# Longer gather run-ahead before the first scatter-adds, table fills moved to the sync queue and paced per block, deeper rings and wider windows for the second scatter-add

A Trainium2 kernel in raw Bass, reviewed for correctness before it was run.

## The reference

~~~python
import numpy as np
import jax
import jax.numpy as jnp
def _softmax(x, axis=-1):
    return jax.nn.softmax(x, axis=axis)
def _gelu(x):
    return jax.nn.gelu(x, approximate=True)
def _silu(x):
    return jax.nn.silu(x)
def _sigmoid(x):
    return jax.nn.sigmoid(x)
def _layernorm(x, axis=-1, eps=1e-05):
    m = jnp.mean(x, axis=axis, keepdims=True)
    v = jnp.var(x, axis=axis, keepdims=True)
    return (x - m) / jnp.sqrt(v + eps)
def _scatter_add(tgt, idx, src, axis=0):
    return tgt.at[idx].add(src)
def _segment_sum(src, seg, n):
    return jax.ops.segment_sum(src, seg, n)
kernel_name = 'mk_gnn_preln_d2_gnn_r64_6a6c5a'
def setup_inputs(seed: int=0):
    np.random.seed(seed)
    _w = jnp.asarray
    def _rec_inputs():
        import jax
        import jax.numpy as jnp
        _gk = jax.random.key(seed)
        x = -0.0007083 + 1.001 * jax.random.normal(jax.random.fold_in(_gk, 1), (100000, 48), jnp.float32)
        src = jax.random.randint(jax.random.fold_in(_gk, 2), (25000,), 0, 100000, jnp.int32)
        dst = jnp.minimum((100000 * jax.random.uniform(jax.random.fold_in(_gk, 3), (25000,)) ** 2.0).astype(jnp.int32), 99999)
        _o = jnp.argsort(dst, stable=True)
        src = src[_o]
        dst = dst[_o]
        edge_attr_40 = jax.random.uniform(jax.random.fold_in(_gk, 13), (25000, 40), jnp.float32, 0.0, 1)
        edge_type_8 = jax.random.randint(jax.random.fold_in(_gk, 15), (25000,), 0, 8, jnp.int32)
        edge_weight = jax.random.uniform(jax.random.fold_in(_gk, 16), (25000,), jnp.float32, 0.0, 6.99999)
        edge_weight1 = jax.random.uniform(jax.random.fold_in(_gk, 17), (25000, 1), jnp.float32, 0.0, 1)
        node_type_119 = jax.random.randint(jax.random.fold_in(_gk, 18), (100000,), 0, 119, jnp.int32)
        node_vec = jax.random.uniform(jax.random.fold_in(_gk, 19), (100000,), jnp.float32, 0.0, 1.49999)
        return (x, src, dst, edge_attr_40, edge_type_8, edge_weight, edge_weight1, node_type_119, node_vec)
    x, src, dst, edge_attr_40, edge_type_8, edge_weight, edge_weight1, node_type_119, node_vec = _rec_inputs()
    def _L0_gnn_setup():
        import jax, jax.numpy as jnp
        import numpy as np
        CUTOFF = 6.0
        LN_EPS = 1e-05
        key = jax.random.key(seed)
        ks = jax.random.split(key, 16)
        N, E, H, R, NEL, G = (50000, 12500, 48, 40, 119, 32)
        inp = {'h': jax.random.normal(ks[0], (N, H), jnp.float32), 'edge_index': jax.random.randint(ks[1], (2, E), 0, N, jnp.int64), 'edge_attr': jax.random.uniform(ks[2], (E, R), jnp.float32), 'distances': jax.random.uniform(ks[3], (E,), jnp.float32) * 7.0, 'atom_z': jax.random.randint(ks[4], (N,), 0, NEL, jnp.int64), 'node_mult': jax.random.uniform(ks[5], (N,), jnp.float32) + 0.5, 'batch': jnp.zeros((N,), jnp.int64), 'W1': jax.random.normal(ks[6], (H, R), jnp.float32) / np.sqrt(R), 'b1': jax.random.normal(ks[7], (H,), jnp.float32) * 0.01, 'W2': jax.random.normal(ks[8], (H, H), jnp.float32) / np.sqrt(H), 'b2': jax.random.normal(ks[9], (H,), jnp.float32) * 0.01, 'emb': jax.random.normal(ks[10], (NEL, G), jnp.float32) * 0.01, 'adaptW': jax.random.normal(ks[11], (G, G), jnp.float32) * 0.01, 'gamma': jnp.ones((H,), jnp.float32), 'beta': jnp.zeros((H,), jnp.float32)}
        return inp
    _L0_gnn_all = _L0_gnn_setup()
    _L0_gnn_in = {k: v for k, v in _L0_gnn_all.items() if k in ('W1', 'b1', 'W2', 'b2', 'emb', 'adaptW', 'gamma', 'beta')}
    del _L0_gnn_all
    def _L1_gnn_setup():
        import jax, jax.numpy as jnp
        import numpy as np
        N_NODES = 50000
        N_EDGES = 25000
        IN_FEAT = 48
        OUT_FEAT = 48
        NUM_RELS = 8
        key = jax.random.key(seed)
        ks = jax.random.split(key, 9)
        s1 = float(np.sqrt(2.0) * np.sqrt(6.0 / (IN_FEAT + IN_FEAT)))
        s2 = float(np.sqrt(2.0) * np.sqrt(6.0 / (IN_FEAT + OUT_FEAT)))
        return {'inputs': jax.random.normal(ks[0], (N_NODES, IN_FEAT), dtype=jnp.float32), 'norm': jax.random.uniform(ks[1], (N_EDGES, 1), dtype=jnp.float32), 'weight1': jax.random.uniform(ks[2], (NUM_RELS, IN_FEAT, IN_FEAT), jnp.float32, -s1, s1), 'weight2': jax.random.uniform(ks[3], (NUM_RELS, IN_FEAT, OUT_FEAT), jnp.float32, -s2, s2), 'bias1': jax.random.normal(ks[4], (IN_FEAT,), dtype=jnp.float32) * 0.1, 'bias2': jax.random.normal(ks[5], (OUT_FEAT,), dtype=jnp.float32) * 0.1, 'src': jax.random.randint(ks[6], (N_EDGES,), 0, N_NODES, dtype=jnp.int64) if jax.config.jax_enable_x64 else jax.random.randint(ks[6], (N_EDGES,), 0, N_NODES).astype(jnp.int32), 'dst': jax.random.randint(ks[7], (N_EDGES,), 0, N_NODES).astype(jnp.int32), 'rel_type': jax.random.randint(ks[8], (N_EDGES,), 0, NUM_RELS).astype(jnp.int32)}
    _L1_gnn_all = _L1_gnn_setup()
    _L1_gnn_in = {k: v for k, v in _L1_gnn_all.items() if k in ('weight1', 'weight2', 'bias1', 'bias2')}
    del _L1_gnn_all
    return {'x': x, 'src': src, 'dst': dst, 'edge_attr_40': edge_attr_40, 'edge_type_8': edge_type_8, 'edge_weight': edge_weight, 'edge_weight1': edge_weight1, 'node_type_119': node_type_119, 'node_vec': node_vec, 'L0_gnn_W1': _L0_gnn_in['W1'], 'L0_gnn_b1': _L0_gnn_in['b1'], 'L0_gnn_W2': _L0_gnn_in['W2'], 'L0_gnn_b2': _L0_gnn_in['b2'], 'L0_gnn_emb': _L0_gnn_in['emb'], 'L0_gnn_adaptW': _L0_gnn_in['adaptW'], 'L0_gnn_gamma': _L0_gnn_in['gamma'], 'L0_gnn_beta': _L0_gnn_in['beta'], 'L1_gnn_weight1': _L1_gnn_in['weight1'], 'L1_gnn_weight2': _L1_gnn_in['weight2'], 'L1_gnn_bias1': _L1_gnn_in['bias1'], 'L1_gnn_bias2': _L1_gnn_in['bias2']}
def reference(x, src, dst, edge_attr_40, edge_type_8, edge_weight, edge_weight1, node_type_119, node_vec, L0_gnn_W1, L0_gnn_b1, L0_gnn_W2, L0_gnn_b2, L0_gnn_emb, L0_gnn_adaptW, L0_gnn_gamma, L0_gnn_beta, L1_gnn_weight1, L1_gnn_weight2, L1_gnn_bias1, L1_gnn_bias2):
    import jax
    import jax.numpy as jnp
    def _L0_gnn_ref(h, edge_index, edge_attr, distances, atom_z, node_mult, batch, W1, b1, W2, b2, emb, adaptW, gamma, beta):
        import jax, jax.numpy as jnp
        import numpy as np
        CUTOFF = 6.0
        LN_EPS = 1e-05
        src, dst = (edge_index[0], edge_index[1])
        N = h.shape[0]
        gate = jax.nn.silu(edge_attr @ W1.T + b1) @ W2.T + b2
        ei = emb[atom_z[src]]
        ej = emb[atom_z[dst]]
        adapt_logit = jnp.sum(ei * (ej @ adaptW.T), axis=-1, keepdims=True)
        gate = gate + adapt_logit
        cw = jnp.where(distances < CUTOFF, 0.5 * (jnp.cos(jnp.pi * distances / CUTOFF) + 1.0), 0.0)
        mj = node_mult[dst]
        msg = gate * h[dst] * (cw * mj)[:, None]
        agg = jax.ops.segment_sum(msg, src, num_segments=N)
        tot = jax.ops.segment_sum(mj, src, num_segments=N)
        agg = agg / jnp.clip(tot, 1e-08, None)[:, None]
        x = h + agg
        mu = jnp.mean(x, axis=-1, keepdims=True)
        var = jnp.mean(jnp.square(x - mu), axis=-1, keepdims=True)
        return (x - mu) / jnp.sqrt(var + LN_EPS) * gamma + beta
    def _L1_gnn_ref(inputs, norm, weight1, weight2, bias1, bias2, src, dst, rel_type):
        import jax, jax.numpy as jnp
        import numpy as np
        N_NODES = 50000
        N_EDGES = 25000
        IN_FEAT = 48
        OUT_FEAT = 48
        NUM_RELS = 8
        h1 = jax.nn.relu(jnp.einsum('ni,rij->nrj', inputs, weight1) + bias1)
        h2 = jnp.einsum('nrj,rjo->nro', h1, weight2)
        msg = h2[src, rel_type] * norm
        agg = jax.ops.segment_sum(msg, dst, num_segments=inputs.shape[0])
        return jax.nn.relu(agg + bias2)
    edge_index = jnp.stack([src, dst])
    batch0 = jnp.zeros((100000,), jnp.int32)
    h = jnp.maximum(_layernorm(x, axis=-1), 0.0)
    x = x + _L0_gnn_ref(h, edge_index, edge_attr_40, edge_weight, node_type_119, node_vec, batch0, L0_gnn_W1, L0_gnn_b1, L0_gnn_W2, L0_gnn_b2, L0_gnn_emb, L0_gnn_adaptW, L0_gnn_gamma, L0_gnn_beta)
    h = jnp.maximum(_layernorm(x, axis=-1), 0.0)
    x = x + _L1_gnn_ref(h, edge_weight1, L1_gnn_weight1, L1_gnn_weight2, L1_gnn_bias1, L1_gnn_bias2, src, dst, edge_type_8)
    return x
_drawn_inputs = setup_inputs
def setup_inputs(seed=0):
    import zlib
    import numpy as np
    out = dict(_drawn_inputs(seed))
    spreads = {'L0_gnn_gamma': (1.0, 0.2), 'L0_gnn_beta': (0.0, 0.1)}
    factors = {'node_vec': 64.0,
     'L0_gnn_b1': 56.771,
     'L0_gnn_b2': 38.141,
     'L0_gnn_emb': 64.0,
     'L0_gnn_adaptW': 64.0,
     'L1_gnn_bias1': 5.931}
    for name, (base, spread) in spreads.items():
        noise = np.random.default_rng([zlib.crc32(name.encode()), seed]).standard_normal(out[name].shape)
        drawn = base * np.exp(spread * noise) if base else spread * noise
        out[name] = jnp.asarray(drawn.astype(out[name].dtype))
    for name, factor in factors.items():
        out[name] = (out[name] * factor).astype(out[name].dtype)
    return out
~~~

## The kernel before

This version passed the check below.

Parts that the change does not touch are left out, as marked.

~~~python
from contextlib import ExitStack
import concourse.bass as bass
from concourse import mybir
import numpy as np
F32 = mybir.dt.float32
I32 = mybir.dt.int32
BF16 = mybir.dt.bfloat16
ALU = mybir.AluOpType
ACT = mybir.ActivationFunctionType
AX_X = mybir.AxisListType.X
P = 128
N = 100000
E = 25000
H = 48
RAD = 40
NREL = 8
NTYPE = 119
GEMB = 32
CUTOFF = 6.0
EPS = 1e-5
TILES = 4
BE = TILES * P
NBLOCK = -(-E // BE)
COLS = NBLOCK * TILES
NR = 16
NP = NBLOCK * P * NR
NT = NP + TILES * P
NULL = N
assert NULL < NP
TW = H + 2
AW = H + 1
XW = 2 * AW
G = TILES + NR
LO = 2 * P
NHI = NP // LO
assert NHI * LO == NP
CW1 = NREL * H
KC = CW1 // P
OFF = -1.0e30
HALF = 64
PC = NR * H
KEPT = PC + 2 * G
AHEAD = 24
ARRIVE = 8
LAG = 12
T2S = 3
FILLS = 14
RUN = 788
assert NT * XW % (FILLS * RUN) == 0
SLOTS = 4
POOL_SET = 14
CONSTS = 13
def window0(b):
    return 2 if b < NBLOCK - AHEAD else TILES
def window1(b):
    return 2 if b < NBLOCK - 6 else TILES
def place(t, w):
    return sum(P * (u % w + 1) for u in range(t))
WIN = max(place(TILES, 2), place(TILES, TILES))
def build(nc, table, both, xt_in_dram, types, edge_src, edge_dst, src_rows, dst_rows, edge_feat, dist, norm, rel,
          w1t, b1, w2b, embt, adaptt, gamma, beta, rw1, rb1, rw2, rb2, out):
    agg0 = nc.dram_tensor("agg0", [2 * NT, AW], F32).ap()
    agg1 = nc.dram_tensor("agg1", [NT, H], F32).ap()
    kept = nc.dram_tensor("kept", [NBLOCK, P, KEPT], F32).ap()
    x_mid = nc.dram_tensor("x_mid", [NBLOCK, P, PC], F32).ap()
    low = nc.dram_tensor("low", [NBLOCK, BE], BF16).ap()
    wide = agg0.rearrange("(n two) w -> n (two w)", two=2)
    wide_chunks = wide[0:NP, :].rearrange("(c p r) w -> c p (r w)", p=P, r=NR)
    fill_to = agg0.rearrange("n w -> (n w)").rearrange("(f p e) -> f p e", f=FILLS, e=RUN)
    fill_from = both.rearrange("n w -> (n w)").rearrange("(f p e) -> f p e", f=FILLS, e=RUN)
    agg1_chunks = agg1[0:NP, :].rearrange("(c p r) w -> c p (r w)", p=P, r=NR)
    out_chunks = out.rearrange("(c p r) w -> c p (r w)", p=P, r=NR)
    with ExitStack() as ctx:
        def sb(name, shape, dt=F32):
            return ctx.enter_context(nc.sbuf_tensor(name, shape, dt))
        def sem(name):
            return ctx.enter_context(nc.semaphore(name))
        def ring_of(make, n, name, *args):
            return [make(f"{name}_{s}", *args) for s in range(n)]
        def pair_of(make, name, *args):
            return ring_of(make, 2, name, *args)
        ident = sb("ident", [P, P])
        centre = sb("centre", [2 * H, 2 * H])
# ... lines 84 to 87 left out
        upto = sb("upto", [P, BE])
        bias_rows = sb("bias_rows", [P, NR, H])
        half_pi = sb("half_pi", [P, 1])
        eps = sb("eps", [P, 1])
# ... lines 92 to 149 left out
        turned = sb("turned", [P, TILES])
        gate_in = pair_of(sb, "gate_in", [HALF, BE])
        glog = sb("glog", [P, TILES, H])
        raw = sb("raw", [P, TILES, H])
        msum = sb("msum", [P, TILES])
        mmean = sb("mmean", [P, TILES])
        msg = pair_of(sb, "msg", [P, TILES, AW])
        t2 = ring_of(sb, T2S, "t2", [P, G, XW])
        kept_in = ring_of(sb, T2S, "kept_in", [P, TILES * H + KEPT])
        junk_l = t2[0][:, :, :].rearrange("p r w -> p (r w)")
        junk_q = t2[1][:, :, :].rearrange("p r w -> p (r w)")
# ... lines 161 to 179 left out
        ygam = sb("ygam", [P, G, H])
        x2 = pair_of(sb, "x2", [P, G, H])
        x2b = sb("x2b", [P, TILES, H])
        stat = sb("stat", [P, TILES])
        nmean = sb("nmean", [P, TILES])
        cen = sb("cen", [P, TILES, H])
        sq = sb("sq", [P, TILES, H])
        evar = sb("evar", [P, TILES])
        estd = sb("estd", [P, TILES])
        erstd = sb("erstd", [P, TILES])
        h2 = sb("h2", [P, TILES, HALF])
        h2_t = sb("h2_t", [P, BE // 2])
        hid1 = sb("hid1", [P, KC, 2, BE // 2])
        msg1_t = sb("msg1_t", [P, BE // 2])
        msg1 = sb("msg1", [P, TILES, H])
        ahead1 = sb("ahead1", [P, TILES])
        turned1 = sb("turned1", [P, TILES])
        once1 = pair_of(sb, "once1", [P, TILES], I32)
        sums1 = pair_of(sb, "sums1", [P, TILES, H])
        agg_last = [v[:, 0:NR, :].rearrange("p r h -> p (r h)") for v in (u, y, ysq, ynrm)]
        x_last = [v[:, 0:PC] for v in (kept_out[0], kept_out[1], xt[0], xt[1])]
        x_beta = [v[:, 0:NR, :] for v in x2]
        out_sb = [v[:, :, :].rearrange("p r h -> p (r h)") for v in (rl[0], rl[1], sqd[0], sqd[1])]
        def psum(name, shape):
            return ctx.enter_context(nc.psum_tensor(name, shape, F32))
        ps_t = psum("ps_t", [P, 512])
        ps_q = psum("ps_q", [P, 512])
        ps_m = psum("ps_m", [P, 512])
        ps_s = psum("ps_s", [P, 512])
        ps_k = pair_of(psum, "ps_k", [P, 2, 512])
        ps_c = ps_k[0]
        ps_l = [ps_k[1][:, a, 0:NHI] for a in range(2)]
        ps_h1 = ps_m[0:H, :]
        ps_gate = ps_s[:, BE // 2:BE // 2 + TILES * H]
        nodes_in = ring_of(sem, ARRIVE, "nodes_in")
        rows_in = pair_of(sem, "rows_in")
        feat_in = pair_of(sem, "feat_in")
        lows_in = pair_of(sem, "lows_in")
        xt_in = pair_of(sem, "xt_in")
        kept_stored = pair_of(sem, "kept_stored")
        chunk_in = ring_of(sem, T2S, "chunk_in")
        ends_in = ring_of(sem, T2S, "ends_in")
        kept_got = ring_of(sem, T2S, "kept_got")
        x_stored = pair_of(sem, "x_stored")
        last_in = ring_of(sem, SLOTS, "last_in")
        out_stored = ring_of(sem, SLOTS, "out_stored")
        names = ("idx_in consts_in types_in_done src_in_done rw1_in rb1_in wide_set agg1_set low_stored added0 added1 "
                 "pool_set vec_set act_set pe_set keys_set low_set "
                 "low_hot_done low_done zsel_done onehot_done turned_t_done onehot_t_done q_done logit_done "
                 "xsum_done xmean_done ec_done ecsq_done var_e_done var_d_done std_done es_done c_done rl_done sqd_done "
                 "rsum_done rmean_done pc_done same_done turned_done once_done coef_done rstd_done coef_r_done hdst_done "
                 "h1_done gate_in_done gate_done glog_done raw_done msum_done mmean_done msg_done weight_done sums_done "
                 "sums_copied "
                 "asum_done amean_done ac_done asq_done arl_done avar_done arsum_done armean_done astd_done aes_done apc_done "
                 "tot_done rtot_done ktot_done u_done y_done ysq_done yssq_done yvar_done ystd_done yrstd_done ynrm_done "
                 "ygam_done x2_done x2b_done stat_done nmean_done cen_done sq_done evar_done estd_done erstd_done rel_done "
                 "h2_done h2t_done h2t_copied k0_done k1_done k2_done relu0_done relu1_done relu2_done m1_done m1_copied "
                 "m1t_done msg1_done same1_done turned1_done once1_done sums1_done sums1_copied "
                 "x_beta_done out_done").split()
        S = {n: sem(n) for n in names}
# ... lines 240 to 242 left out
        def uses(b, slots):
            return b // slots + 1
        blk = ctx.enter_context(nc.Block())
        @blk.sync
        def _(sp):
# ... lines 248 to 258 left out
            def load_xt(c):
                need(sp, S["c_done"], c - 1)
                sp.dma_start(xt[c % 2][0:2 * H, :], xt_in_dram[c]).then_inc(xt_in[c % 2], 16)
            sp.dma_start(dst_all[:, :], edge_dst).then_inc(S["idx_in"], 16)
            sp.dma_start(src_in[:, :], src_rows).then_inc(S["src_in_done"], 16)
            sp.dma_start(src_all[:, :], edge_src).then_inc(S["idx_in"], 16)
# ... lines 265 to 284 left out
            load_feat(1)
            sp.wait_ge(S["low_stored"], 16)
            load_lows(0)
            load_lows(1)
            sp.wait_ge(S["pool_set"], POOL_SET + 6)
            for h in (0, HALF):
                sp.dma_start(rw1_sb[h:h + H, :], rw1).then_inc(S["rw1_in"], 16)
            sp.dma_start(rw2_sb[:, :, 0:H], rw2.rearrange("(k p) h -> p k h", p=P)).then_inc(S["rw1_in"], 16)
            for r in range(NREL):
                for h in (0, HALF):
                    sp.dma_start(rw1_sb[h + H + r:h + H + r + 1, r * H:(r + 1) * H],
                                 rb1.rearrange("(o n) -> o n", o=1)).then_inc(S["rb1_in"], 16)
            sp.wait_ge(S["vec_set"], 3)
            sp.dma_start(agg1[NP:NT, :].rearrange("(p r) w -> p (r w)", p=P),
                         bias_rows[:, 0:TILES, :].rearrange("p r w -> p (r w)")).then_inc(S["agg1_set"], 16)
            for b in range(NBLOCK):
                if b + 2 < NBLOCK:
                    load_lows(b + 2)
                    load_xt(b + 2)
                    load_rows(b + 2)
                    load_feat(b + 2)
                sp.dma_start(agg1_chunks[b], bias_rows[:, :, :].rearrange("p r w -> p (r w)")).then_inc(S["agg1_set"], 16)
                sp.wait_ge(S["std_done"], b + 1)
                sp.wait_ge(S["es_done"], b + 1)
                sp.wait_ge(S["pc_done"], b + 1)
                sp.dma_start(kept[b], kept_out[b % 2][:, :]).then_inc(kept_stored[b % 2], 16)
            sp.wait_ge(kept_stored[0], 16 * uses(NBLOCK - 1, 2))
            sp.wait_ge(kept_stored[1], 16 * uses(NBLOCK - 2, 2))
            sp.wait_ge(S["added0"], 16 * COLS)
            def load_chunk(b):
                s = b % T2S
                need(sp, S["x2_done"], b - T2S + 1)
                sp.dma_start(t2[s][:, TILES:G, :].rearrange("p r w -> p (r w)"), wide_chunks[b]).then_inc(chunk_in[s], 16)
                sp.dma_start(kept_in[s][:, TILES * H:TILES * H + KEPT], kept[b]).then_inc(kept_got[s], 16)
            def load_rows1(b):
                need(sp, S["same1_done"], b - 1)
                sp.dma_start(rows[b % 2][:, :], dst_rows[b:b + 1, :].to_broadcast([P, BE])).then_inc(rows_in[b % 2], 16)
# ... lines 322 to 333 left out
            sp.wait_ge(x_stored[1], 16 * uses(NBLOCK - 2, 2))
            sp.wait_ge(S["added1"], 16 * COLS)
            for b in range(NBLOCK):
                s = b % SLOTS
                need(sp, S["out_done"], b - SLOTS + 1)
                sp.dma_start(agg_last[s][:, :], agg1_chunks[b]).then_inc(last_in[s], 16)
                sp.dma_start(x_last[s][:, :], x_mid[b]).then_inc(last_in[s], 16)
            for s in range(SLOTS):
                sp.wait_ge(out_stored[s], 16 * ((NBLOCK - 1 - s) // SLOTS + 1))
        @blk.gpsimd
        def _(pool):
            def gather(b):
                need(pool, S["hdst_done"], b - AHEAD + 1)
                need(pool, S["weight_done"], b - AHEAD + 1)
                for t in range(TILES):
                    gather_tile(b, t)
            def gather_tile(b, t):
                s = b % AHEAD
                c = b * TILES + t
                if t == 0:
                    need(pool, nodes_in[b % ARRIVE], 16 * TILES * (b // ARRIVE))
                pool.indirect_dma_start(nodes[s][:, t, :], None, table,
                                        bass.IndirectOffsetOnAxis(ap=dst_all[:, c:c + 1], axis=0)).then_inc(nodes_in[b % ARRIVE], 16)
            nc.gpsimd.memset(ident[:, :], 0.0).then_inc(S["pool_set"], 1)
            nc.gpsimd.memset(upto[:, :], 1.0).then_inc(S["pool_set"], 1)
            nc.gpsimd.memset(centre[:, :], -1.0 / H).then_inc(S["pool_set"], 1)
            nc.gpsimd.iota(iota_lo[:, :], pattern=[[P, 2]], base=0, channel_multiplier=1,
                           allow_small_or_imprecise_dtypes=True).then_inc(S["pool_set"], 1)
            pool.wait_ge(S["idx_in"], 32)
            gather(0)
            nc.gpsimd.iota(iota_hi[:, :], pattern=[[1, NHI]], base=0, channel_multiplier=0,
# ... lines 365 to 377 left out
            nc.gpsimd.memset(rw1_sb[:, :], OFF).then_inc(S["pool_set"], 1)
            pool.wait_ge(S["pool_set"], POOL_SET)
            nc.gpsimd.affine_select(out=ident[:, :], in_=ident[:, :], compare_op=ALU.not_equal, fill=1.0, base=0,
                                    pattern=[[-1, P]], channel_multiplier=1).then_inc(S["pool_set"], 1)
            nc.gpsimd.affine_select(out=upto[:, BE - P:BE], in_=upto[:, BE - P:BE], compare_op=ALU.is_ge, fill=0.0,
                                    base=0, pattern=[[-1, P]], channel_multiplier=1).then_inc(S["pool_set"], 1)
            nc.gpsimd.affine_select(out=centre[:, 0:H], in_=centre[:, 0:H], compare_op=ALU.is_ge, fill=0.0, base=H - 1,
                                    pattern=[[0, H]], channel_multiplier=-1).then_inc(S["pool_set"], 1)
            nc.gpsimd.affine_select(out=centre[:, H:2 * H], in_=centre[:, H:2 * H], compare_op=ALU.is_ge, fill=0.0, base=-H,
                                    pattern=[[0, H]], channel_multiplier=1).then_inc(S["pool_set"], 1)
            nc.gpsimd.memset(rw2_sb[:, :, :], 0.0).then_inc(S["pool_set"], 1)
            nc.gpsimd.memset(h2[:, :, :], 0.0).then_inc(S["pool_set"], 1)
            def add0(b, t):
                c = b * TILES + t
                if t % window0(b) == 0:
                    need(pool, S["added0"], 16 * c)
                pool.indirect_dma_start(agg0, bass.IndirectOffsetOnAxis(ap=once[b % LAG][:, t:t + 1], axis=0),
                                        sums[b % LAG][:, t, :], None, compute_op=ALU.add).then_inc(S["added0"], 16)
            for b in range(1, AHEAD):
                gather(b)
            pool.wait_ge(S["wide_set"], 16 * FILLS)
            for b in range(NBLOCK):
                pool.wait_ge(S["once_done"], b + 1)
                pool.wait_ge(S["sums_copied"], b + 1)
                add0(b, 0)
                add0(b, 1)
                if b + AHEAD < NBLOCK:
                    pool.wait_ge(S["hdst_done"], b + 1)
                    pool.wait_ge(S["weight_done"], b + 1)
                    gather_tile(b + AHEAD, 0)
                    gather_tile(b + AHEAD, 1)
                add0(b, 2)
                add0(b, 3)
                if b + AHEAD < NBLOCK:
                    gather_tile(b + AHEAD, 2)
                    gather_tile(b + AHEAD, 3)
            pool.wait_ge(S["added0"], 16 * COLS)
            def gather_wide(b, t):
                c = b * TILES + t
                if t == 0:
                    need(pool, S["x2_done"], b - T2S + 1)
                pool.indirect_dma_start(t2[b % T2S][:, t, :], None, wide,
                                        bass.IndirectOffsetOnAxis(ap=src_all[:, c:c + 1], axis=0)).then_inc(ends_in[b % T2S], 16)
            def add1(b, t):
                c = b * TILES + t
                if t == 0:
                    pool.wait_ge(S["once1_done"], b + 1)
                    pool.wait_ge(S["sums1_copied"], b + 1)
                if t % window1(b) == 0:
                    need(pool, S["added1"], 16 * c)
                pool.indirect_dma_start(agg1, bass.IndirectOffsetOnAxis(ap=once1[b % 2][:, t:t + 1], axis=0),
                                        sums1[b % 2][:, t, :], None, compute_op=ALU.add).then_inc(S["added1"], 16)
            lead = 6
            for b in range(lead):
                for t in range(TILES):
                    gather_wide(b, t)
            pool.wait_ge(S["agg1_set"], 16 * (NBLOCK + 1))
            for b in range(NBLOCK):
                add1(b, 0)
                add1(b, 1)
                if b + lead < NBLOCK:
                    gather_wide(b + lead, 0)
                    gather_wide(b + lead, 1)
                add1(b, 2)
                add1(b, 3)
                if b + lead < NBLOCK:
                    gather_wide(b + lead, 2)
                    gather_wide(b + lead, 3)
            pool.wait_ge(S["added1"], 16 * COLS)
        @blk.tensor
        def _(pe):
            mm = nc.tensor.matmul
            pe.wait_ge(S["consts_in"], 16 * CONSTS)
            mm(ps_t[0:GEMB, 0:NTYPE], adaptt_sb[:, :], embt_sb[:, :], start=True, stop=True).then_inc(S["pe_set"], 1)
            pe.wait_ge(S["vec_set"], 1)
            mm(ps_q[0:NTYPE, 0:NTYPE], ada[:, :], embt_sb[:, :], start=True, stop=True).then_inc(S["pe_set"], 1)
            pe.wait_ge(S["pool_set"], POOL_SET + 6)
            pe.wait_ge(S["vec_set"], 4)
            def centred(c):
                need(pe, xt_in[c % 2], 16 * uses(c, 2))
                need(pe, S["rl_done"], c)
                need(pe, S["sqd_done"], c)
                for q in range(NR // 2):
# ... lines 461 to 474 left out
            def sums_within(w, width, kept_same, m):
                for t in range(TILES):
                    a = t - t % w
                    for v in range(t, a + w):
                        at = place(v, w) + (t - a) * P
                        last = mm(ps_s[:, t * width:(t + 1) * width], kept_same[:, at:at + P], m[:, v, :],
                                  start=(v == t), stop=(v == a + w - 1))
                return last
            def sums0(b):
                pe.wait_ge(S["msg_done"], b + 1)
                pe.wait_ge(S["weight_done"], b + 1)
                pe.wait_ge(S["same_done"], b + 1)
                need(pe, S["sums_copied"], b)
# ... lines 488 to 524 left out
            for b in range(2, NBLOCK + 3):
# ... lines 526 to 553 left out
                if f >= 0:
                    pe.wait_ge(S["same1_done"], f + 1)
                    pe.wait_ge(S["msg1_done"], f + 1)
                    need(pe, S["sums1_copied"], f)
                    sums_within(window1(f), H, same[f % 2], msg1).then_inc(S["sums1_done"], 1)
                if e < NBLOCK:
                    need(pe, S["m1_copied"], e)
                    for k in range(KC):
                        pe.wait_ge(S[f"relu{k}_done"], e + 1)
                        for h in range(2):
                            last = mm(ps_m[HALF * h:HALF * (h + 1), 0:BE // 2], rw2_sb[:, k, :], hid1[:, k, h, :],
                                      start=(k == 0), stop=(k == KC - 1))
                    last.then_inc(S["m1_done"], 1)
        @blk.scalar
        def _(act):
            A = nc.scalar.activation
            for f in range(FILLS):
                act.dma_start(fill_to[f], fill_from[f]).then_inc(S["wide_set"], 16)
            act.wait_ge(S["pool_set"], POOL_SET)
            act.wait_ge(S["vec_set"], 5)
            A(cw_b[:, :], cw_a[:, :], ACT.Sin, bias=half_pi[:, :], scale=-float(np.pi) / CUTOFF).then_inc(S["act_set"], 1)
            act.wait_ge(S["consts_in"], 16 * CONSTS)
            def hidden(c):
                s = c % 2
                act.wait_ge(S["c_done"], c + 1)
                need(act, S["pc_done"], c - 1)
                need(act, S["var_d_done"], c - 1)
                A(sqd[s][:, :, :].rearrange("p (h r) f -> p h (r f)", h=2), ps_c[:, :, 0:NR // 2 * H], ACT.Square).then_inc(S["sqd_done"], 1)
                A(rl[s][:, :, :].rearrange("p (h r) f -> p h (r f)", h=2), ps_c[:, :, 0:NR // 2 * H], ACT.Relu).then_inc(S["rl_done"], 1)
            def gate_hidden(b):
                act.wait_ge(S["h1_done"], b + 1)
                need(act, S["gate_done"], b - 1)
                A(gate_in[b % 2][0:H, :], ps_h1, ACT.Silu, bias=b1_sb[0:H, :], scale=1.0).then_inc(S["gate_in_done"], 1)
            def sums0_copy(b):
                act.wait_ge(S["sums_done"], b + 1)
                need(act, S["added0"], 16 * TILES * (b - LAG + 1))
                nc.scalar.copy(sums[b % LAG][:, :, :].rearrange("p t w -> p (t w)"), ps_s[:, 0:TILES * AW]).then_inc(S["sums_copied"], 1)
            gate_hidden(0)
            hidden(0)
            for b in range(NBLOCK):
                act.wait_ge(nodes_in[b % ARRIVE], 16 * TILES * uses(b, ARRIVE))
                need(act, S["sums_done"], b - 1)
                nc.scalar.copy(msg[b % 2][:, :, H:AW], nodes[b % AHEAD][:, :, H:H + 1]).then_inc(S["weight_done"], 1)
                act.wait_ge(S["ec_done"], b + 1)
                need(act, S["var_e_done"], b)
                A(ecsq[:, :, :], ec[:, :, :], ACT.Square).then_inc(S["ecsq_done"], 1)
                act.wait_ge(S["turned_t_done"], b + 1)
                need(act, S["q_done"], b)
                nc.scalar.copy(onehot_t[:, :], ps_t[0:NTYPE, :]).then_inc(S["onehot_t_done"], 1)
                if b > 0:
                    sums0_copy(b - 1)
# ... lines 605 to 612 left out
            for b in range(-1, NBLOCK + 3):
                a, e, f = b + 1, b - 1, b - 2
                g = b - 3
                if 0 <= f < NBLOCK:
                    act.wait_ge(S["h2t_done"], f + 1)
                    need(act, S["k2_done"], f)
                    nc.scalar.copy(h2_t[:, :], ps_t[:, 0:BE // 2]).then_inc(S["h2t_copied"], 1)
                if 0 <= g:
                    act.wait_ge(S["m1t_done"], g + 1)
# ... lines 622 to 636 left out
                if 0 <= e < NBLOCK:
                    act.wait_ge(S["cen_done"], e + 1)
                    need(act, S["evar_done"], e)
                    A(sq[:, :, :], cen[:, :, :], ACT.Square).then_inc(S["sq_done"], 1)
                if 0 <= f < NBLOCK:
                    act.wait_ge(S["k1_done"], f + 1)
                    A(hid1[:, 1, :, :], ps_k[1][:, :, 0:BE // 2], ACT.Relu).then_inc(S["relu1_done"], 1)
                    act.wait_ge(S["k2_done"], f + 1)
                    A(hid1[:, 2, :, :], ps_k[0][:, :, 0:BE // 2], ACT.Relu).then_inc(S["relu2_done"], 1)
                if 0 <= b < NBLOCK:
                    act.wait_ge(S["y_done"], b + 1)
                    need(act, S["yssq_done"], b)
                    A(ysq[:, :, :], y[:, :, :], ACT.Square).then_inc(S["ysq_done"], 1)
                if 0 <= g:
                    act.wait_ge(S["sums1_done"], g + 1)
                    need(act, S["added1"], 16 * TILES * (g - 1))
                    nc.scalar.copy(sums1[g % 2][:, :, :].rearrange("p t w -> p (t w)"), ps_s[:, 0:TILES * H]).then_inc(S["sums1_copied"], 1)
                if a < NBLOCK:
                    act.wait_ge(S["avar_done"], a + 1)
                    need(act, kept_got[a % T2S], 16 * uses(a, T2S))
                    A(kept_in[a % T2S][:, TILES * H + PC:TILES * H + PC + TILES], avar[:, :], ACT.Sqrt, bias=eps[:, :],
                      scale=1.0 / H).then_inc(S["astd_done"], 1)
                if 0 <= e < NBLOCK:
                    act.wait_ge(S["evar_done"], e + 1)
                    need(act, S["erstd_done"], e)
                    A(estd[:, :], evar[:, :], ACT.Sqrt, bias=eps[:, :], scale=1.0 / H).then_inc(S["estd_done"], 1)
                if 0 <= b < NBLOCK:
                    act.wait_ge(S["yvar_done"], b + 1)
                    need(act, S["yrstd_done"], b)
                    A(ystd[:, :], yvar[:, :], ACT.Sqrt).then_inc(S["ystd_done"], 1)
                if 0 <= f < NBLOCK:
                    act.wait_ge(S["m1_done"], f + 1)
                    need(act, S["m1t_done"], f)
                    nc.scalar.copy(msg1_t[:, :], ps_m[:, 0:BE // 2]).then_inc(S["m1_copied"], 1)
            for b in range(NBLOCK):
                s = b % SLOTS
# ... lines 673 to 675 left out
        def _(dve):
            V = nc.vector
            def cols(a, n):
                return a.unsqueeze(2).to_broadcast([P, a.shape[1], n])
            def each(a, n):
                return a.unsqueeze(1).to_broadcast([P, n, a.shape[1]])
            dve.wait_ge(S["src_in_done"], 16)
            V.tensor_scalar(low_int[:, :], src_in[:, :], LO - 1, None, ALU.bitwise_and).then_inc(S["low_set"], 1)
            dve.wait_ge(S["low_set"], 1)
            V.tensor_copy(low_sb[:, :], low_int[:, :]).then_inc(S["low_set"], 1)
            dve.wait_ge(S["types_in_done"], 16)
            V.tensor_copy(types_lo[:, :, :].rearrange("p k n -> p (k n)"), types_in[:, :])
            dve.wait_ge(S["idx_in"], 32)
            V.tensor_scalar(hi_int[:, :], src_all[:, :], 8, None, ALU.logical_shift_right).then_inc(S["keys_set"], 1)
            V.tensor_scalar(key_all[:, :], src_all[:, :], 2.0, 1.0, ALU.mult, ALU.add).then_inc(S["keys_set"], 1)
            dve.wait_ge(S["keys_set"], 2)
            V.tensor_copy(hi_all[:, :], hi_int[:, :]).then_inc(S["keys_set"], 1)
            dve.wait_ge(S["pool_set"], POOL_SET)
            V.tensor_tensor(turn0_all[:, :], turn0_all[:, :], key_all[:, :], ALU.subtract).then_inc(S["keys_set"], 1)
            V.tensor_tensor(turn1_all[:, :], turn1_all[:, :], dst_all[:, :], ALU.subtract).then_inc(S["keys_set"], 1)
            dve.wait_ge(S["consts_in"], 16 * CONSTS)
            dve.wait_ge(S["pe_set"], 1)
            V.tensor_copy(ada[:, :], ps_t[0:GEMB, 0:NTYPE]).then_inc(S["vec_set"], 1)
            dve.wait_ge(S["pe_set"], 2)
            V.tensor_copy(q_sb[:, :], ps_q[0:NTYPE, 0:NTYPE]).then_inc(S["vec_set"], 1)
            V.tensor_copy(bias_rows[:, :, :], each(rb2_b[:, :], NR)).then_inc(S["vec_set"], 1)
            dve.wait_ge(S["pool_set"], POOL_SET + 4)
            V.tensor_tensor(centre[:, :], centre[:, :], ident[0:2 * H, 0:2 * H], ALU.add).then_inc(S["vec_set"], 1)
            V.tensor_scalar(cw_all[:, :], dist_sb[:, :], -1.0, CUTOFF, ALU.mult, ALU.min).then_inc(S["act_set"], 1)
            V.tensor_scalar(cw_b[:, :], dist_sb[:, :], CUTOFF, None, ALU.min).then_inc(S["act_set"], 1)
            dve.wait_ge(S["act_set"], 2)
            V.tensor_tensor(cw_a[:, :], cw_all[:, :], cw_b[:, :], ALU.max).then_inc(S["vec_set"], 1)
# ... lines 708 to 738 left out
            for b in range(NBLOCK):
# ... lines 740 to 753 left out
                dve.wait_ge(S["xsum_done"], b + 1)
                V.tensor_scalar(xmean[:, :], xsum[:, :], -1.0 / H, None, ALU.mult).then_inc(S["xmean_done"], 1)
                same_up_to(b, window0(b), src_all, ahead, 2, 3)
                dve.wait_ge(S["xmean_done"], b + 1)
# ... lines 758 to 779 left out
                dve.wait_ge(S["rsum_done"], b + 1)
                V.tensor_scalar(rmean[:, :], rsum[:, :], -1.0 / H, None, ALU.mult).then_inc(S["rmean_done"], 1)
                if b + 1 < NBLOCK:
                    type_of(b + 1, 0)
# ... lines 784 to 807 left out
                V.scalar_tensor_tensor(out=hdst[:, :, :], in0=ec[:, :, :], scalar=0.0, in1=cols(coef_r[:, :], H), op0=ALU.max,
                                       op1=ALU.mult).then_inc(S["hdst_done"], 1)
                dve.wait_ge(S["hdst_done"], b + 1)
                dve.wait_ge(S["glog_done"], b + 1)
                V.tensor_tensor(raw[:, :, :], glog[:, :, :], hdst[:, :, :], ALU.mult).then_inc(S["raw_done"], 1)
                dve.wait_ge(S["raw_done"], b + 1)
                V.tensor_reduce(msum[:, :], raw[:, :, :], AX_X, ALU.add).then_inc(S["msum_done"], 1)
                dve.wait_ge(S["msum_done"], b + 1)
                V.tensor_scalar(mmean[:, :], msum[:, :], -1.0 / H, None, ALU.mult).then_inc(S["mmean_done"], 1)
                dve.wait_ge(S["mmean_done"], b + 1)
                need(dve, S["sums_done"], b - 1)
                V.tensor_tensor(msg[s][:, :, 0:H], raw[:, :, :], cols(mmean[:, :], H), ALU.add).then_inc(S["msg_done"], 1)
            S2 = TILES * H
            ST, ES = S2 + PC, S2 + PC + G
            for b in range(-1, NBLOCK + 2):
# ... lines 823 to 828 left out
                if yes:
                    dve.wait_ge(chunk_in[b % T2S], 16 * uses(b, T2S))
                    V.tensor_scalar(tot[:, :], on[:, :, XW - 1:XW].rearrange("p r o -> p (r o)"), 1e-8, None, ALU.max).then_inc(S["tot_done"], 1)
                if a < NBLOCK:
                    dve.wait_ge(ends_in[a % T2S], 16 * TILES * uses(a, T2S))
# ... lines 834 to 840 left out
                if a < NBLOCK:
                    dve.wait_ge(S["asum_done"], a + 1)
                    V.tensor_scalar(amean[:, :], asum[:, :], -1.0 / H, None, ALU.mult).then_inc(S["amean_done"], 1)
                if yes:
                    dve.wait_ge(S["rtot_done"], b + 1)
# ... lines 846 to 848 left out
                if 0 <= e < NBLOCK:
                    dve.wait_ge(S["stat_done"], e + 1)
                    V.tensor_scalar(nmean[:, :], stat[:, :], -1.0 / H, None, ALU.mult).then_inc(S["nmean_done"], 1)
                if a < NBLOCK:
                    dve.wait_ge(S["amean_done"], a + 1)
# ... lines 854 to 870 left out
                if 0 <= d:
                    dve.wait_ge(rows_in[d % 2], 16 * (uses(NBLOCK - 1 - d % 2, 2) + uses(d, 2)))
                    need(dve, S["sums1_done"], d - 1)
                    same_up_to(d, window1(d), dst_all, ahead1).then_inc(S["same1_done"], 1)
                if a < NBLOCK:
                    dve.wait_ge(S["asq_done"], a + 1)
# ... lines 877 to 884 left out
                if a < NBLOCK:
                    dve.wait_ge(S["arsum_done"], a + 1)
                    V.tensor_scalar(armean[:, :], arsum[:, :], -1.0 / H, None, ALU.mult).then_inc(S["armean_done"], 1)
                    dve.wait_ge(S["avar_done"], a + 1)
                    dve.wait_ge(kept_got[a % T2S], 16 * uses(a, T2S))
# ... lines 890 to 893 left out
                if 0 <= d:
                    dve.wait_ge(S["same1_done"], d + 1)
                    V.scalar_tensor_tensor(out=turned1[:, :], in0=ahead1[:, :], scalar=1.0, in1=turn1_all[:, d * TILES:(d + 1) * TILES],
                                           op0=ALU.is_gt, op1=ALU.mult).then_inc(S["turned1_done"], 1)
                if yes:
                    dve.wait_ge(S["yssq_done"], b + 1)
                    dve.wait_ge(S["aes_done"], b + 1)
                    need(dve, S["ystd_done"], b)
                    V.scalar_tensor_tensor(out=yvar[:, :], in0=yssq[:, :], scalar=1.0 / H, in1=kin[:, ES:ES + G], op0=ALU.mult,
                                           op1=ALU.add).then_inc(S["yvar_done"], 1)
                if a < NBLOCK:
                    dve.wait_ge(S["armean_done"], a + 1)
                    V.tensor_tensor(kin_a[:, 0:S2].rearrange("p (t f) -> p t f", f=H), arl[:, :, :], cols(armean[:, :], H),
                                    ALU.add).then_inc(S["apc_done"], 1)
                if 0 <= e < NBLOCK:
                    dve.wait_ge(S["estd_done"], e + 1)
                    V.reciprocal(erstd[:, :], estd[:, :]).then_inc(S["erstd_done"], 1)
                if 0 <= d:
                    dve.wait_ge(S["turned1_done"], d + 1)
                    need(dve, S["added1"], 16 * TILES * (d - 1))
                    V.tensor_tensor(once1[d % 2][:, :], dst_all[:, d * TILES:(d + 1) * TILES], turned1[:, :], ALU.add).then_inc(S["once1_done"], 1)
                if 0 <= e < NBLOCK:
                    dve.wait_ge(S["erstd_done"], e + 1)
                    V.scalar_tensor_tensor(out=h2[:, :, 0:H], in0=cen[:, :, :], scalar=0.0, in1=cols(erstd[:, :], H), op0=ALU.max,
                                           op1=ALU.mult).then_inc(S["h2_done"], 1)
                if yes:
                    dve.wait_ge(S["ystd_done"], b + 1)
                    V.reciprocal(yrstd[:, :], ystd[:, :]).then_inc(S["yrstd_done"], 1)
                    dve.wait_ge(S["yrstd_done"], b + 1)
                    V.tensor_tensor(ynrm[:, :, :], y[:, :, :], cols(yrstd[:, :], H), ALU.mult).then_inc(S["ynrm_done"], 1)
                    dve.wait_ge(S["ynrm_done"], b + 1)
                    V.tensor_tensor(ygam[:, :, :], ynrm[:, :, :], each(gamma_b[:, :], G), ALU.mult).then_inc(S["ygam_done"], 1)
                    dve.wait_ge(S["ygam_done"], b + 1)
                    need(dve, x_stored[b % 2], 16 * (b // 2))
                    V.tensor_tensor(x2[b % 2][:, :, :], ygam[:, :, :], on[:, :, 0:H], ALU.add).then_inc(S["x2_done"], 1)
                    dve.wait_ge(S["x2_done"], b + 1)
# ... lines 930 to 940 left out
def kernel(**inputs):
# ... lines 942 to 945 left out
    def edges(v, fill=0):
        full = np.full((ep,), fill, v.dtype)
        full[:E] = v.reshape(-1)
        return full.reshape(NBLOCK, TILES, P)
    def columns(v):
        return v.transpose(2, 0, 1).reshape(P, COLS)
    src, dst = edges(a["src"].astype(np.int32), NULL), edges(a["dst"].astype(np.int32), NULL)
    x = np.zeros((NP, H), np.float32)
# ... lines 954 to 991 left out
    for name, v in arrays.items():
        v = np.ascontiguousarray(v)
        given[f"in_{name}"] = v
        aps.append(nc.dram_tensor(f"in_{name}", v.shape, mybir.dt.from_np(v.dtype), kind="ExternalInput").ap())
    out = nc.dram_tensor("out_0", (NP, H), F32, kind="ExternalOutput").ap()
# ... lines 997 to 1000 left out
~~~

## The change

The change lets the gpsimd queue run 36 blocks of node gathers (`PRERUN`) before the first scatter-add of layer 0, while still using a ring of 24 node slots. The 14 fills of `agg0` leave the scalar queue and go out from the sync queue, one per block, with the `agg1` bias writes spread over the remaining blocks. In layer 1 the `once1` and `sums1` buffers become rings of four, every window covers all four tiles, and a block's four adds are issued together ahead of the next gathers.

~~~diff
--- before.py
+++ after.py
@@ -42,19 +42,22 @@
 KEPT = PC + 2 * G
 AHEAD = 24
 ARRIVE = 8
 LAG = 12
+LAG1 = 4
+AHEAD1 = 6
+PRERUN = 36
 T2S = 3
 FILLS = 14
 RUN = 788
 assert NT * XW % (FILLS * RUN) == 0
 SLOTS = 4
 POOL_SET = 14
 CONSTS = 13
 def window0(b):
-    return 2 if b < NBLOCK - AHEAD else TILES
+    return 2 if b < NBLOCK - PRERUN else TILES
 def window1(b):
-    return 2 if b < NBLOCK - 6 else TILES
+    return TILES
 def place(t, w):
     return sum(P * (u % w + 1) for u in range(t))
 WIN = max(place(TILES, 2), place(TILES, TILES))
 def build(nc, table, both, xt_in_dram, types, edge_src, edge_dst, src_rows, dst_rows, edge_feat, dist, norm, rel,
@@ -193,10 +196,10 @@
         msg1_t = sb("msg1_t", [P, BE // 2])
         msg1 = sb("msg1", [P, TILES, H])
         ahead1 = sb("ahead1", [P, TILES])
         turned1 = sb("turned1", [P, TILES])
-        once1 = pair_of(sb, "once1", [P, TILES], I32)
-        sums1 = pair_of(sb, "sums1", [P, TILES, H])
+        once1 = ring_of(sb, LAG1, "once1", [P, TILES], I32)
+        sums1 = ring_of(sb, LAG1, "sums1", [P, TILES, H])
         agg_last = [v[:, 0:NR, :].rearrange("p r h -> p (r h)") for v in (u, y, ysq, ynrm)]
         x_last = [v[:, 0:PC] for v in (kept_out[0], kept_out[1], xt[0], xt[1])]
         x_beta = [v[:, 0:NR, :] for v in x2]
         out_sb = [v[:, :, :].rearrange("p r h -> p (r h)") for v in (rl[0], rl[1], sqd[0], sqd[1])]
@@ -296,15 +299,20 @@
                                  rb1.rearrange("(o n) -> o n", o=1)).then_inc(S["rb1_in"], 16)
             sp.wait_ge(S["vec_set"], 3)
             sp.dma_start(agg1[NP:NT, :].rearrange("(p r) w -> p (r w)", p=P),
                          bias_rows[:, 0:TILES, :].rearrange("p r w -> p (r w)")).then_inc(S["agg1_set"], 16)
+            rows_set = 0
             for b in range(NBLOCK):
+                if b < FILLS:
+                    sp.dma_start(fill_to[b], fill_from[b]).then_inc(S["wide_set"], 16)
                 if b + 2 < NBLOCK:
                     load_lows(b + 2)
                     load_xt(b + 2)
                     load_rows(b + 2)
                     load_feat(b + 2)
-                sp.dma_start(agg1_chunks[b], bias_rows[:, :, :].rearrange("p r w -> p (r w)")).then_inc(S["agg1_set"], 16)
+                while rows_set * (NBLOCK - FILLS) < (b + 1 - FILLS) * NBLOCK:
+                    sp.dma_start(agg1_chunks[rows_set], bias_rows[:, :, :].rearrange("p r w -> p (r w)")).then_inc(S["agg1_set"], 16)
+                    rows_set += 1
                 sp.wait_ge(S["std_done"], b + 1)
                 sp.wait_ge(S["es_done"], b + 1)
                 sp.wait_ge(S["pc_done"], b + 1)
                 sp.dma_start(kept[b], kept_out[b % 2][:, :]).then_inc(kept_stored[b % 2], 16)
@@ -392,26 +400,27 @@
                 if t % window0(b) == 0:
                     need(pool, S["added0"], 16 * c)
                 pool.indirect_dma_start(agg0, bass.IndirectOffsetOnAxis(ap=once[b % LAG][:, t:t + 1], axis=0),
                                         sums[b % LAG][:, t, :], None, compute_op=ALU.add).then_inc(S["added0"], 16)
-            for b in range(1, AHEAD):
+            for b in range(1, PRERUN):
                 gather(b)
             pool.wait_ge(S["wide_set"], 16 * FILLS)
             for b in range(NBLOCK):
                 pool.wait_ge(S["once_done"], b + 1)
                 pool.wait_ge(S["sums_copied"], b + 1)
+                more = b + PRERUN
                 add0(b, 0)
                 add0(b, 1)
-                if b + AHEAD < NBLOCK:
-                    pool.wait_ge(S["hdst_done"], b + 1)
-                    pool.wait_ge(S["weight_done"], b + 1)
-                    gather_tile(b + AHEAD, 0)
-                    gather_tile(b + AHEAD, 1)
+                if more < NBLOCK:
+                    need(pool, S["hdst_done"], more - AHEAD + 1)
+                    need(pool, S["weight_done"], more - AHEAD + 1)
+                    gather_tile(more, 0)
+                    gather_tile(more, 1)
                 add0(b, 2)
                 add0(b, 3)
-                if b + AHEAD < NBLOCK:
-                    gather_tile(b + AHEAD, 2)
-                    gather_tile(b + AHEAD, 3)
+                if more < NBLOCK:
+                    gather_tile(more, 2)
+                    gather_tile(more, 3)
             pool.wait_ge(S["added0"], 16 * COLS)
             def gather_wide(b, t):
                 c = b * TILES + t
                 if t == 0:
@@ -424,26 +433,20 @@
                     pool.wait_ge(S["once1_done"], b + 1)
                     pool.wait_ge(S["sums1_copied"], b + 1)
                 if t % window1(b) == 0:
                     need(pool, S["added1"], 16 * c)
-                pool.indirect_dma_start(agg1, bass.IndirectOffsetOnAxis(ap=once1[b % 2][:, t:t + 1], axis=0),
-                                        sums1[b % 2][:, t, :], None, compute_op=ALU.add).then_inc(S["added1"], 16)
-            lead = 6
-            for b in range(lead):
+                pool.indirect_dma_start(agg1, bass.IndirectOffsetOnAxis(ap=once1[b % LAG1][:, t:t + 1], axis=0),
+                                        sums1[b % LAG1][:, t, :], None, compute_op=ALU.add).then_inc(S["added1"], 16)
+            for b in range(AHEAD1):
                 for t in range(TILES):
                     gather_wide(b, t)
             pool.wait_ge(S["agg1_set"], 16 * (NBLOCK + 1))
             for b in range(NBLOCK):
-                add1(b, 0)
-                add1(b, 1)
-                if b + lead < NBLOCK:
-                    gather_wide(b + lead, 0)
-                    gather_wide(b + lead, 1)
-                add1(b, 2)
-                add1(b, 3)
-                if b + lead < NBLOCK:
-                    gather_wide(b + lead, 2)
-                    gather_wide(b + lead, 3)
+                for t in range(TILES):
+                    add1(b, t)
+                if b + AHEAD1 < NBLOCK:
+                    for t in range(TILES):
+                        gather_wide(b + AHEAD1, t)
             pool.wait_ge(S["added1"], 16 * COLS)
         @blk.tensor
         def _(pe):
             mm = nc.tensor.matmul
@@ -566,10 +569,8 @@
                     last.then_inc(S["m1_done"], 1)
         @blk.scalar
         def _(act):
             A = nc.scalar.activation
-            for f in range(FILLS):
-                act.dma_start(fill_to[f], fill_from[f]).then_inc(S["wide_set"], 16)
             act.wait_ge(S["pool_set"], POOL_SET)
             act.wait_ge(S["vec_set"], 5)
             A(cw_b[:, :], cw_a[:, :], ACT.Sin, bias=half_pi[:, :], scale=-float(np.pi) / CUTOFF).then_inc(S["act_set"], 1)
             act.wait_ge(S["consts_in"], 16 * CONSTS)
@@ -648,10 +649,10 @@
                     need(act, S["yssq_done"], b)
                     A(ysq[:, :, :], y[:, :, :], ACT.Square).then_inc(S["ysq_done"], 1)
                 if 0 <= g:
                     act.wait_ge(S["sums1_done"], g + 1)
-                    need(act, S["added1"], 16 * TILES * (g - 1))
-                    nc.scalar.copy(sums1[g % 2][:, :, :].rearrange("p t w -> p (t w)"), ps_s[:, 0:TILES * H]).then_inc(S["sums1_copied"], 1)
+                    need(act, S["added1"], 16 * TILES * (g - LAG1 + 1))
+                    nc.scalar.copy(sums1[g % LAG1][:, :, :].rearrange("p t w -> p (t w)"), ps_s[:, 0:TILES * H]).then_inc(S["sums1_copied"], 1)
                 if a < NBLOCK:
                     act.wait_ge(S["avar_done"], a + 1)
                     need(act, kept_got[a % T2S], 16 * uses(a, T2S))
                     A(kept_in[a % T2S][:, TILES * H + PC:TILES * H + PC + TILES], avar[:, :], ACT.Sqrt, bias=eps[:, :],
@@ -909,10 +910,10 @@
                     dve.wait_ge(S["estd_done"], e + 1)
                     V.reciprocal(erstd[:, :], estd[:, :]).then_inc(S["erstd_done"], 1)
                 if 0 <= d:
                     dve.wait_ge(S["turned1_done"], d + 1)
-                    need(dve, S["added1"], 16 * TILES * (d - 1))
-                    V.tensor_tensor(once1[d % 2][:, :], dst_all[:, d * TILES:(d + 1) * TILES], turned1[:, :], ALU.add).then_inc(S["once1_done"], 1)
+                    need(dve, S["added1"], 16 * TILES * (d - LAG1 + 1))
+                    V.tensor_tensor(once1[d % LAG1][:, :], dst_all[:, d * TILES:(d + 1) * TILES], turned1[:, :], ALU.add).then_inc(S["once1_done"], 1)
                 if 0 <= e < NBLOCK:
                     dve.wait_ge(S["erstd_done"], e + 1)
                     V.scalar_tensor_tensor(out=h2[:, :, 0:H], in0=cen[:, :, :], scalar=0.0, in1=cols(erstd[:, :], H), op0=ALU.max,
                                            op1=ALU.mult).then_inc(S["h2_done"], 1)
~~~

## The check

The check is the build for the chip, then a run in the instruction-level simulator with its race detector on. The run must end, and the outputs must be finite and agree with the reference within bounds. The ways it can end:

A. it passes
B. a data race: two accesses to the same memory (SBUF, PSUM or DRAM) that nothing orders, a PSUM bank conflict among them
C. a semaphore race: a wait that different increments can meet, or an increment or clear that is not ordered with a wait and can change what the wait sees
D. deadlock or hang: instructions wait on each other for ever, whether the build finds the cycle, the simulator stops, or the run times out
E. NaN or inf turns up in an output or on the way
F. wrong values: finite, but they differ from the reference by more than the check allows
G. a read of memory that was never written or still holds another tile's data, or an access out of bounds
H. the build refuses the kernel: no space, an operand or instruction that the hardware rules do not allow, or a check of the builder such as low-precision accumulation
I. the chip stops the program with an error

## The review, before the run

Constants: NBLOCK = 49, TILES = 4, AHEAD = 24, LAG = 12, PRERUN = 36, FILLS = 14, COLS = 196.

**Layer 1 rings: safe.**
- `once1[d % LAG1]` and `sums1[g % LAG1]` are rewritten after `added1` reaches 64*(d-3), so adds of block d-4 are finished.
- With `window1` = 4, add1 of block k is issued only after `added1` >= 64*k. Each such count therefore has one meaning.
- `gather_wide(b + 6)` needs `x2_done` >= b+4. DVE reaches x2(b+3) after once1(b+1), which needs only 64*(b-2), already met.

**`agg1_set` count: safe.** The `while` sends nothing through b = 13, two at b = 14, and stops at `rows_set` = 49 when b = 48. With the tail write that is 50, matching `16 * (NBLOCK + 1)`.

**Windows: safe.** `window0` is 2 exactly where gathers are interleaved (b < 13). Both widths ran before, and `WIN` covers both.

**Node ring reuse: ordered.** Block m overwrites the slot of m-24 after `hdst_done` and `weight_done` reach m-23. `nodes_in` handling is unchanged.

**SBUF.** The two rings add about 1.5 KiB per partition. Heavy aliasing suggests a tight budget, so a small risk remains.

**Fills paced by blocks: doubtful.**
- Fill 13 is issued in SP trip 13, after trip 12 has waited for `std_done`, `es_done` and `pc_done` >= 13.
- Pool waits for all 14 fills before any add.
- Block 12 is the first block whose `once` slot needs an add to finish. If DVE writes once(12) before pc(12) or es(12), this is already a cycle. The order lies in omitted lines.

**Layer 0 adds against gathers: the place that deserves the least trust.**
- Pre-run: gather(35) needs `hdst_done` >= 12, blocks 0 to 11. Those blocks use fresh `once` and `sums` slots, so it is reachable.
- Pool trip b = 0 issues `add0(0, 0)` and `add0(0, 1)`. Then `more` = 36, and `need(pool, S["hdst_done"], more - AHEAD + 1)` waits for 13, which is hdst of block 12.
- Only after that wait come `add0(0, 2)` and `add0(0, 3)`. `added0` can reach only 32.
- On DVE, block 12 writes `once[12 % 12]`, which is `once[0]`, the offset table of all four block-0 adds. The write is in omitted lines. The previous version passed the race detector, so it must wait for `added0` >= 16*4*(12-12+1) = 64, as `sums0_copy` does with `b - LAG + 1`.
- That write comes before hdst(12). The code from hdst to the end of the trip is fully shown (`raw`, `msum`, `mmean`, `msg`) and contains no `once`. No epilogue follows the loop, so once(b) is not deferred to a later trip. DVE takes its stream in order.
- So Pool waits for hdst(12), DVE waits at once(12) for 64, and the missing 32 counts belong to adds queued behind Pool's wait. `hdst_done` stops at 12 and `added0` at 32.

No other engine can break this, since only Pool increments `added0`. In the old loop, trip b waited for `hdst_done` >= b+1, twelve blocks behind the LAG limit. Setting the run-ahead to AHEAD + LAG uses up that whole margin, and the split of a block's adds around the gathers takes it one step too far. A PRERUN of 35, or gathers issued after all four adds, would open this particular cycle.

If the fill order is also bad, Pool stops earlier at `wide_set`. The class of failure is the same.

**Numerics and layouts:** the arithmetic is unchanged apart from window grouping, which was already exercised.

Chances: A 4%, B 1%, C 1%, D 91%, E 0%, F 1%, G 0%, H 2%, I 0%.

Forecast: D

## The result

The version deadlocked.

~~~text
DeadlockException: Deadlock detected!
simulate(): machine quiescent with 19 timeline(s) still parked — deadlock:
  core 0 I-13241: parked on SemWait { wait: SyncWait { sync_type: semaphore, id: 146, ant_name: Some("added0"), wait_mode: sem_ge_imm, wait_value: Some(64), wait_reg: None }, receive_overhead_ns: 7 }
  core 0 I-13243: parked on DeviceAcquire { device: Engine { engine: DVE, component: WAIT_STAGE }, role: OTHER, parts: DeviceParts { mask: 65535, mode: 0 } }
  core 0 I-13245: parked on DeviceAcquire { device: Engine { engine: DVE, component: WAIT_STAGE }, role: OTHER, parts: DeviceParts { mask: 65535, mode: 0 } }
  core 0 I-13247: parked on DeviceAcquire { device: Engine { engine: DVE, component: WAIT_STAGE }, role: OTHER, parts: DeviceParts { mask: 65535, mode: 0 } }
  core 0 I-13249: parked on DeviceAcquire { device: Engine { engine: DVE, component: WAIT_STAGE }, role: OTHER, parts: DeviceParts { mask: 65535, mode: 0 } }
  core 0 I-13251: parked on DeviceAcquire { device: Engine { engine: DVE, component: WAIT_STAGE }, role: OTHER, parts: DeviceParts { mask: 65535, mode: 0 } }
  core 0 I-13253: parked on DeviceAcquire { device: Engine { engine: DVE, component: WAIT_STAGE }, role: OTHER, parts: DeviceParts { mask: 65535, mode: 0 } }
  core 0 I-1740: parked on SemWait { wait: SyncWait { sync_type: semaphore, id: 143, ant_name: Some("wide_set"), wait_mode: sem_ge_imm, wait_value: Some(224), wait_reg: None }, receive_overhead_ns: 8 }
  core 0 I-270: parked on SemWait { wait: SyncWait { sync_type: semaphore, id: 175, ant_name: Some("pc_done"), wait_mode: sem_ge_imm, wait_value: Some(13), wait_reg: None }, receive_overhead_ns: 0 }
  core 0 I-4770: parked on DeviceAcquire { device: Engine { engine: PE, component: WAIT_STAGE }, role: OTHER, parts: DeviceParts { mask: 65535, mode: 0 } }
  core 0 I-4770: parked on SemWait { wait: SyncWait { sync_type: semaphore, id: 156, ant_name: Some("zsel_done"), wait_mode: sem_ge_imm, wait_value: Some(53), wait_reg: None }, receive_overhead_ns: 29 }
  core 0 I-4771: parked on DeviceAcquire { device: Engine { engine: PE, component: WAIT_STAGE }, role: OTHER, parts: DeviceParts { mask: 65535, mode: 0 } }
  core 0 I-4773: parked on DeviceAcquire { device: Engine { engine: PE, component: WAIT_STAGE }, role: OTHER, parts: DeviceParts { mask: 65535, mode: 0 } }
  core 0 I-4774: parked on DeviceAcquire { device: Engine { engine: PE, component: WAIT_STAGE }, role: OTHER, parts: DeviceParts { mask: 65535, mode: 0 } }
[cut]
~~~

## The repair

A later version passed the same check. Against the failing version:

~~~diff
--- before.py
+++ after.py
@@ -36,19 +36,19 @@
 assert NHI * LO == NP
 CW1 = NREL * H
 KC = CW1 // P
 OFF = -1.0e30
 HALF = 64
 PC = NR * H
 KEPT = PC + 2 * G
 AHEAD = 24
 ARRIVE = 8
-LAG = 12
+LAG = 18
 LAG1 = 4
 AHEAD1 = 6
 PRERUN = 36
 T2S = 3
 FILLS = 14
 RUN = 788
 assert NT * XW % (FILLS * RUN) == 0
 SLOTS = 4
 POOL_SET = 14
@@ -118,19 +118,18 @@
         zs_all = sb("zs_all", [P, COLS])
         norm_all = sb("norm_all", [P, COLS])
         rel_all = sb("rel_all", [P, COLS], I32)
         types_in = sb("types_in", [P, 2 * NHI], I32)
         types_lo = sb("types_lo", [P, 2, NHI], BF16)
         src_in = sb("src_in", [NBLOCK, BE], I32)
         low_int = sb("low_int", [NBLOCK, BE], I32)
         low_sb = sb("low_sb", [NBLOCK, BE], BF16)
         nodes = ring_of(sb, AHEAD, "nodes", [P, TILES, TW])
-        sums = ring_of(sb, LAG, "sums", [P, TILES, AW])
         once = ring_of(sb, LAG, "once", [P, TILES], I32)
         rows = pair_of(sb, "rows", [P, BE], I32)
         feat = pair_of(sb, "feat", [RAD, BE])
         lows = pair_of(sb, "lows", [P, BE], BF16)
         xt = pair_of(sb, "xt", [P, NR // 2 * P])
         same = pair_of(sb, "same", [P, WIN])
         low_hot = sb("low_hot", [P, 2, BE], BF16)
         rl = pair_of(sb, "rl", [P, NR, H])
         sqd = pair_of(sb, "sqd", [P, NR, H])
@@ -175,18 +174,20 @@
         u = sb("u", [P, G, H])
         y = sb("y", [P, G, H])
         ysq = sb("ysq", [P, G, H])
         yssq = sb("yssq", [P, G])
         yvar = sb("yvar", [P, G])
         ystd = sb("ystd", [P, G])
         yrstd = sb("yrstd", [P, G])
         ynrm = sb("ynrm", [P, G, H])
         ygam = sb("ygam", [P, G, H])
+        sums = [v[:, :, :].rearrange("p r h -> p (r h)")[:, k * TILES * AW:(k + 1) * TILES * AW].rearrange("p (t w) -> p t w", w=AW)
+                for v in (u, y, ysq, ynrm, ygam) for k in range(4)][0:LAG]
         x2 = pair_of(sb, "x2", [P, G, H])
         x2b = sb("x2b", [P, TILES, H])
         stat = sb("stat", [P, TILES])
         nmean = sb("nmean", [P, TILES])
         cen = sb("cen", [P, TILES, H])
         sq = sb("sq", [P, TILES, H])
         evar = sb("evar", [P, TILES])
         estd = sb("estd", [P, TILES])
         erstd = sb("erstd", [P, TILES])
~~~

## Which parts matter

Each of these was run through the same check:

- only the part of the repair at lines 45 to 45 (from `LAG = 12`) of the failing version: was refused by the build ("AssertionError: ran out of SBUF while allocating tensor sums1_3 (dt.float32[128, 4, 48]); need 768B, have 576B (base=228768, top=229344) /   line 998, in kernel: build(nc, *aps, out) /   line 201, in build: sums1 = ring_of(sb, LAG1, "sums1", [P, TILES, H])")
- only the part of the repair at lines 184 to 184 (from `x2 = pair_of(sb, "x2", [P, G, H])`) of the failing version: deadlocked, as before
- the repair without its part at lines 45 to 45 (from `LAG = 12`) of the failing version: deadlocked, as before
- the repair without its part at lines 127 to 127 (from `sums = ring_of(sb, LAG, "sums", [P, TILES, AW])`) of the failing version: was refused by the build ("AssertionError: ran out of SBUF while allocating tensor sums1_3 (dt.float32[128, 4, 48]); need 768B, have 576B (base=228768, top=229344) /   line 1000, in kernel: build(nc, *aps, out) /   line 203, in build: sums1 = ring_of(sb, LAG1, "sums1", [P, TILES, H])")

## Why

The kernel deadlocks in layer 0, in a three-engine ring made by moving the fills of `agg0` onto the sync queue and pacing them by block.

**Each engine in code order**
- Sync queue. The change issues `fill_to[b]` at the top of trip b, under `if b < FILLS:`. Before its closing `kept` store, trip b waits for `std_done`, `es_done` and `pc_done` at b + 1. Fill 13, the last of 14, is therefore behind the trip 12 wait for `pc_done` >= 13. The tool shows that wait parked at 13.
- Gpsimd. `pool.wait_ge(S["wide_set"], 16 * FILLS)` stands after the pre-run gathers and before the loop that contains every `add0`. The tool shows it parked at 224 = 16 * 14. The sync queue has issued only fills 0 to 12, so at most 208 can arrive.
- Vector. A wait for `added0` >= 64 is parked, and the instructions numbered just after it queue for the DVE wait stage. The line is left out. By the form used in `sums0_copy`, 16 * TILES * (b - LAG + 1) with `LAG = 12` gives 64 at b = 12, the first block that reuses a `once` slot. `pc_done` never reaches 13, so pc(12) lies behind this wait. That placement is inferred from the two parked values.

The ring: gpsimd waits for fill 13, the sync queue must pass pc(12) to issue it, DVE must pass the reuse wait to do pc(12), and only gpsimd's adds raise `added0`. No add has been issued. In the old version the scalar queue issued all the fills first, behind no wait, so the ring could not form.

**A second cycle, not reached.** Trip 0 of the gpsimd loop waits for `hdst_done` >= 36 - 24 + 1 = 13 with two of block 0's adds issued, while once(12) needs all four. By count this would also stop the kernel at `LAG = 12` once the fills were repaired (not run). `PRERUN` is not needed for the first ring, since the `wide_set` wait precedes the adds whatever its value.

**The repair.** `LAG = 18` is the cure. Blocks 0 to 17 then use fresh slots. DVE passes block 12, the sync queue reaches trip 13 and issues fill 13, and gpsimd starts adding. It also opens the second cycle: trip b waits for block b + 12, whose slot needs only 64 * (b - 5). This is a true cure, because none of the blocks that fill 13 waits for needs an add any more.

Moving `sums` onto `u`, `y`, `ysq`, `ynrm` and `ygam` only makes room. `LAG = 18` alone was refused by the build: `need 768B, have 576B`. Dropping the removal of the `sums` ring was refused with the same numbers. The aliased list without the `LAG` line deadlocked as before. The space fits: 4 * 196 = 784 of 960 elements in each tensor, and 20 slots for 18. The sync queue loads the layer 1 chunks only after all `added0` counts, and the full repair passed the check.

By count `LAG = 13` would already open both cycles (not run). Issuing all 14 fills before the paced loop would open only the first (not run). The layer 1 rings and the `window1` change have no part in the deadlock and remain in the repaired version.

The evidence does not show the left-out DVE lines, nor whether the second cycle would have been reported as computed.

## On a chip

It would hang on a chip too, since the three engines wait on semaphores that nothing can raise. This rests on the code and on the Trainium skill page "Debugging Trainium Hangs", which lists an unsatisfiable set of semaphore waits among the usual causes of a kernel-level hang.

## The review in hindsight

The letter was right, and the ring that stopped the run was written down: "Fill 13 is issued in SP trip 13, after trip 12 has waited", and "Block 12 is the first block whose `once` slot needs an add to finish". The review left it conditional because the order of once(12) and pc(12) is in left-out lines, which is fair. It also said that in that case gpsimd stops earlier at `wide_set`, and it did.

The flaw is one of emphasis. The review gave "the place that deserves the least trust" to the interleaved gathers and concluded "`hdst_done` stops at 12 and `added0` at 32". The run never got that far: gpsimd was still before its first add, so `added0` had no increment. The shown lines already gave the order of the two places, since the `wide_set` wait stands ahead of the add loop. The second cycle is sound by count, but it was not what failed first.

## What to carry to other kernels

When work that one queue waits for moves into another queue's paced loop, find the trip that issues its last piece and every wait in front of it. Then check whether those waits can be met while the first queue still stands at its own wait. The depth of each ring whose slots are released by work behind the first queue's wait, and whose reuse wait stands ahead of a signal that trip waits for, must cover the blocks that trip waits for: here 14 paced fills needed 13 blocks finished before any add, and the `once` ring held 12. A deeper ring costs SBUF, so check the space too; in the runs here `LAG = 18` built only once the `sums` buffers shared space with tensors of a later phase.
